# A change to a kernel

A Trainium2 kernel in raw Bass for eight cores. Each change is traced through the code before it is run; then its result is given, and at the end why.

## The inputs

From the reference program:

~~~python
kernel_name = 'mk_seq_postln_d1_jaxref_r4_db0c2b'
~~~

The reference program's inputs, by name, type and shape, before any split over the cores:

~~~text
L0_attn_hidden_states: float32 [2, 2048, 512]
L0_attn_Wq: float32 [512, 512]
L0_attn_bq: float32 [512]
L0_attn_Wk: float32 [256, 512]
L0_attn_bk: float32 [256]
L0_attn_Wv: float32 [256, 512]
L0_attn_bv: float32 [256]
L0_attn_Wo: float32 [512, 512]
L0_attn_bo: float32 [512]
L0_attn_rand_matrix: float32 [16, 32]
L0_ffn_gate_W_packed: int32 [4096, 256]
L0_ffn_gate_scales: float32 [4096, 16]
L0_ffn_up_W_packed: int32 [4096, 256]
L0_ffn_up_scales: float32 [4096, 16]
L0_ffn_down_W_packed: int32 [512, 2048]
L0_ffn_down_scales: float32 [512, 128]
~~~

## The kernel

This version passes the check below.

~~~python
from contextlib import ExitStack
import concourse.bass as bass
from concourse import mybir
ALU = mybir.AluOpType
ACT = mybir.ActivationFunctionType
AX = mybir.AxisListType
F32 = mybir.dt.float32
F16 = mybir.dt.float16
I32 = mybir.dt.int32
U16 = mybir.dt.uint16
U8 = mybir.dt.uint8
F8 = mybir.dt.float8e5
P = 128
CORES = 8
HID = 512
HEADS = 16
KV_HEADS = 8
GROUP = HEADS // KV_HEADS
D = HID // HEADS
E = D // 2
BATCH = 2
SEQ = 2048
TOKENS = BATCH * SEQ
MLP = 4096
TB = TOKENS // CORES
QUARTERS = SEQ // TB
TT = TB // P
KT = HID // P
KVW = KV_HEADS * D
QKV = HID + 2 * KVW
HALF_HEADS = HEADS // 2
HALF_ROWS = TB // 2
QK_JOBS = (KVW + HID) // P
JOBS_OF = (range(0, 4), range(4, 6))
NORM_HEADS = KV_HEADS + HEADS
FIRST_HEADS = KV_HEADS + HALF_HEADS
UNITS = 2 * TT
CH = 512
CHUNKS = MLP // CH
NT = CH // P
UC = 512
UNIT_KINDS = (("hidden", 0), ("hidden", 1), ("hidden", 2), ("down", 0), ("hidden", 3), ("down", 1))
UPC = len(UNIT_KINDS)
ALL_UNITS = CHUNKS * UPC
UW = 2 * UC
WBUF = UPC * 2 * UW
HALVES = ((0, 0), (0, 1), (1, 0))
W_SCALE = 256.0
X1_SCALE = 1024.0
FFN_SCALE = 256.0
INTER_SCALE = 0.25
G_SCALE = X1_SCALE * FFN_SCALE
FP4_BITS = 2.0 ** 14
LN_EPS = 1e-5
NORM_EPS = 1e-6
TWO_PI = 6.283185307179586
HALF_TURN = 3.1415925
ROUND = 1.5 * 2.0 ** 23
GELU_C = 0.7978845608028654
GELU_A = 0.044715
RSQRT_SEED = float(0x5F3759DF - (2 << 23) - (1 << 31))
WARM_UPS = 10
PAIRS = HALF_HEADS * KV_HEADS
SCORE_SCALE = -2.0 * GROUP / D
SCORE_SHIFT = GROUP * E / D / SCORE_SCALE
C_IDENT = 0
C_ONES4 = C_IDENT + P
ONES_AT = FIRST_HEADS - 4
C_SIGN = C_ONES4 + 2 * FIRST_HEADS - 4
C_BIAS = C_SIGN + 1
C_END = C_BIAS + QK_JOBS
BOTH = ((0, HALF_ROWS), (HALF_ROWS, TB))
STEPS = ([(0, lo, hi) for lo, hi in BOTH] + [(c, 0, TB) for c in range(1, CHUNKS - 1)] +
         [(CHUNKS - 1, lo, hi) for lo, hi in BOTH])
TURNS = [(c, nt, lo, hi) for c, lo, hi in STEPS for nt in range(NT)]
LAST = len(TURNS)
def downs_before(turn):
    return sum((hi - lo) // P for _, _, lo, hi in TURNS[:max(turn, 0)])
def last_turn(chunk, row=None):
    return max(t for t, (c, _, lo, hi) in enumerate(TURNS) if c == chunk and (row is None or lo <= row < hi))
def unit_of(chunk, kind, n):
    return chunk * UPC + UNIT_KINDS.index((kind, n))
def units_of_turn(turn):
    return UNIT_PLAN.get(turn, ())
class Own:
    def __init__(self, eng, sem):
        self.eng, self.sem, self.n = eng, sem, 0
    def tick(self, ins):
        ins.then_inc(self.sem, 1)
        self.n += 1
    def wait(self, but=0):
        self.eng.wait_ge(self.sem, self.n - but)
    def done(self, ins):
        self.tick(ins)
        self.wait()
def build(nc, xblk, x_rows, wqkv_d, wo_d, r_d, consts_d, bv_d, bo_d, table_d, codes_d, scales_d, out):
    with ExitStack() as ctx:
        def sb(name, cols, dt=F32):
            return ctx.enter_context(nc.sbuf_tensor(name, [P, cols], dt))
        def sem(name):
            return ctx.enter_context(nc.semaphore(name))
        def carve(t, off, cols, dt=F32):
            size = 2 if t.dtype == F16 else 4
            nbytes = cols * (2 if dt in (F16, U16) else 4)
            v = t[:, off // size:(off + nbytes) // size]
            return v if t.dtype == dt else v.bitcast(dt)
        WCOLS = QKV // 2
        PART = KT * WCOLS
        ZA = sb("zone_a", HALF_HEADS * KV_HEADS * TT * D)
        ZB = sb("zone_b", QK_JOBS * 3 * TB)
        ZC = sb("zone_c", 2 * 2 * PART, F16)
        ZD = sb("zone_d", 4 * HALF_HEADS * KV_HEADS * E)
        W0 = sb("weights_0", WBUF, F16)
        XT = sb("x_transposed", 2 * KT * TB, F16)
        WO = sb("wo_rows", KT * HID)
        XROWS = sb("rows", TT * HID)
        TAB = sb("rotary_table", 2 * TB)
        ANG = sb("angles", 512 + TT * KV_HEADS * E)
        V = sb("values", TT * KVW)
        OT = sb("o_transposed", 2 * KT * P)
        CODES = sb("code_ring", 2 * UC, I32)
        SCL = sb("scale_ring", 2 * UC)
        C8 = sb("codes8", 2 * UC, U8)
        BITS = sb("fp4_bits", 2 * UW, U8)
        SIGN = sb("fp4_sign", UW, U8)
        W32 = sb("weights32", 2 * UW)
        misc_cols = (("cst", C_END), ("rdir", 2 * 4 * E), ("bv", KVW), ("bo", HID), ("norms", TT * NORM_HEADS), ("roots", TB),
                     ("score", UNITS * HALF_HEADS * KV_HEADS), ("stat", 56), ("biases", QK_JOBS), ("scratch", 1),
                     ("turns", 2 * FIRST_HEADS * E))
        MISC = sb("misc", sum(n for _, n in misc_cols))
        part_of, at = {}, 0
        for name, n in misc_cols:
            part_of[name] = MISC[:, at:at + n]
            at += n
        cst, bv, bo, stat = (part_of[n] for n in ("cst", "bv", "bo", "stat"))
        biases, scratch, turns = (part_of[n] for n in ("biases", "scratch", "turns"))
        rdir = part_of["rdir"]
        roots = part_of["roots"]
        norms = [part_of["norms"][:, lo * TT:hi * TT].rearrange("p (t n) -> p t n", t=TT)
                 for lo, hi in ((0, FIRST_HEADS), (FIRST_HEADS, NORM_HEADS))]
        score = part_of["score"].rearrange("p (u n) -> p u n", u=UNITS)
        ident = cst[:, C_IDENT:C_IDENT + P]
        wraw = carve(ZA, 0, 2 * PART).rearrange("p (c k n) -> p c k n", c=2, k=KT)
        xs = carve(ZA, 8 * PART, KT * TB).rearrange("p (k n) -> p k n", k=KT)
        ring32 = [carve(ZB, 8 * TB * k, 2 * TB) for k in range(QK_JOBS)]
        squares = carve(ZB, QK_JOBS * 8 * TB, QK_JOBS * TB).rearrange("p (s n) -> p s n", s=QK_JOBS)
        prod = [carve(z, 0, HALF_HEADS * KV_HEADS * TT * D).rearrange("p (h g t d) -> p h g t d", h=HALF_HEADS,
                                                                    g=KV_HEADS, t=TT) for z in (ZA, ZB)]
        weights = [W0[:, :], carve(ZA, 0, WBUF, F16), carve(ZB, 0, WBUF, F16)]
        wqkv = ZC[:, :].rearrange("p (c h k n) -> p c h k n", c=2, h=2, k=KT)
        zbuf = carve(ZC, 0, 2 * TB).rearrange("p (b n) -> p b n", b=2)
        gelu = carve(ZC, 8 * TB, 2 * TB).rearrange("p (b n) -> p b n", b=2)
        inter32 = carve(ZC, 16 * TB, 2 * TB).rearrange("p (b n) -> p b n", b=2)
        dif = ZD[:, :].rearrange("p (u n) -> p u n", u=4)
        inter = carve(ZD, 0, NT * 2 * TB, F16).rearrange("p (s h n) -> p s h n", s=NT, h=2)
        xt = XT[:, :].rearrange("p (h k n) -> p h k n", h=2, k=KT)
        wo = WO[:, :].rearrange("p (k n) -> p k n", k=KT)
        rows = XROWS[:, :].rearrange("p (t n) -> p t n", t=TT)
        tab = TAB[:, :].rearrange("p (c n) -> p c n", c=2)
        key_angles = ANG[:, 512:].rearrange("p (t n) -> p t n", t=TT)
        warm = carve(V, 0, TB, F16)
        val = V[:, :].rearrange("p (t n) -> p t n", t=TT)
        ot = OT[:, :].rearrange("p (b n) -> p b n", b=2)
        def heads_of(half):
            return 4 * len(JOBS_OF[half])
        def unit_weights(u, half):
            base = ((u % UPC) * 2 + half) * UW
            return weights[(u // UPC) % 3][:, base:base + UW]
        def hidden_weight(c, m, kt, half, nt):
            base = (kt % 2) * UC + (kt // 2 * 2 + m) * P
            return unit_weights(unit_of(c, "hidden", nt), half)[:, base:base + P]
        def down_weight(c, nt, half):
            return unit_weights(unit_of(c, "down", nt // 2), half)[:, (nt % 2) * UC:(nt % 2 + 1) * UC]
        def two(t, n, cols):
            return t[:, (n % 2) * cols:(n % 2 + 1) * cols]
        def by_nibble(v):
            return v.rearrange("p (n c) -> p n c", n=2)
        bank = [ctx.enter_context(nc.psum_tensor(f"bank{b}", [P, 512], F32))[:, :] for b in range(8)]
        job, value_bank, norm_bank = bank[0:4] + bank[0:2], bank[2:4], bank[6]
        feat = (bank[4:6], bank[7:8])
        score_bank = bank[3]
        row_bank = bank[0:2] + bank[6:8]
        gate, up, down = bank[4:6], bank[2:4], row_bank
        x_loaded = [sem(f"x_loaded_{k}") for k in range(KT)]
        wraw_loaded = [[sem(f"wraw_loaded_{c}_{k}") for k in range(KT)] for c in range(2)]
        constants_loaded, table_loaded = sem("constants_loaded"), sem("table_loaded")
        biases_loaded = sem("out_biases_loaded")
        wo_loaded, rows_loaded, rows_biased = sem("wo_loaded"), sem("rows_loaded"), sem("rows_biased")
        codes_loaded = [sem(f"codes_loaded_{b}") for b in range(2)]
        scales_loaded = [sem(f"scales_loaded_{b}") for b in range(2)]
        zeroed = sem("zeroed")
        x_hi, x_lo = sem("x_hi"), sem("x_lo")
        wqkv_hi, wqkv_lo = sem("wqkv_hi"), sem("wqkv_lo")
        prepared = sem("prepared")
        job_ready, rotated = sem("job_ready"), sem("rotated")
        value_ready, value_used = sem("value_ready"), sem("value_used")
        squared = sem("squared")
        norm_summed, norm_ready, norm_turned = sem("norm_summed"), sem("norm_ready"), sem("norm_turned")
        norm_used = sem("norm_inverted")
        feat_ready, feat_used = sem("feat_ready"), sem("feat_used")
        dif_ready, dif_used = sem("dif_ready"), sem("dif_used")
        sin_ready, sin2_ready = sem("sin_ready"), sem("sin2_ready")
        score_ready = sem("score_ready")
        prod_ready, prod_ready_pool = sem("prod_ready"), sem("prod_ready_pool")
        sum_ready = sem("sum_ready")
        ot_ready = sem("ot_ready")
        att_ready, x1_ready, tr_ready = sem("att_ready"), sem("x1_ready"), sem("tr_ready")
        x1_hi, x1_lo = sem("x1_hi"), sem("x1_lo")
        c8_ready, w32_ready = sem("c8_ready"), sem("w32_ready")
        weight_hi, weight_lo = sem("weight_hi"), sem("weight_lo")
        gate_ready, up_ready = sem("gate_ready"), sem("up_ready")
        gate_squared, z_ready, tanh_ready = sem("gate_squared"), sem("z_ready"), sem("tanh_ready")
        inter_ready, inter_hi, inter_lo = sem("inter_ready"), sem("inter_hi"), sem("inter_lo")
        down_ready = sem("down_ready")
        out_ready, out_written = sem("out_ready"), sem("out_written")
        own_sem, own_dq_sem = sem("vector_own"), sem("vector_own_dequant")
        block = ctx.enter_context(nc.Block())
        def ge(eng, semaphore, value):
            if value > 0:
                eng.wait_ge(semaphore, value)
        def raw_score(u):
            if u in POOL_UNITS:
                return score[:, u, :]
            at = DVE_UNITS.index(u)
            return score_bank[:, at * PAIRS:(at + 1) * PAIRS]
        def product_operands(n):
            rt, tt = divmod(n, TT)
            half, quarter = divmod(rt, 2)
            shape = [P, HALF_HEADS // 2, KV_HEADS, D]
            heads = slice(quarter * (HALF_HEADS // 2), (quarter + 1) * (HALF_HEADS // 2))
            return (prod[half][:, heads, :, tt, :],
                    raw_score(half * TT + tt).rearrange("p (h g) -> p h g", g=KV_HEADS)[:, heads, :].unsqueeze(3)
                    .to_broadcast(shape),
                    val[:, tt, :].rearrange("p (g d) -> p g d", d=D).unsqueeze(1).to_broadcast(shape))
        def products_by(pool, below):
            order = [n for step, n in (POOL_ORDER if pool else VECTOR_ORDER) if step == "product"]
            return max(i + 1 for i, n in enumerate(order) if n < below)
        @block.sync
        def _(sp):
            def load_weights(c, k):
                sp.dma_start(wraw[:, c, k, :], wqkv_d[c, k]).then_inc(wraw_loaded[c][k], 16)
            for k in range(KT):
                sp.dma_start(xs[:, k, :], xblk[:, k * TB:(k + 1) * TB]).then_inc(x_loaded[k], 16)
                load_weights(0, k)
            sp.dma_start(cst, consts_d).then_inc(constants_loaded, 16)
            sp.dma_start(rdir, r_d).then_inc(constants_loaded, 16)
            sp.dma_start(TAB[:, :], table_d).then_inc(table_loaded, 16)
            def load_unit(u):
                ge(sp, c8_ready, u - 1)
                sp.dma_start(two(CODES, u, UC), codes_d[u]).then_inc(codes_loaded[u % 2], 16)
                ge(sp, w32_ready, u - 1)
                sp.dma_start(two(SCL, u, UC), scales_d[u]).then_inc(scales_loaded[u % 2], 16)
            for k in range(KT):
                load_weights(1, k)
            load_unit(0)
            sp.dma_start(bv, bv_d.partition_broadcast(P)).then_inc(biases_loaded, 16)
            sp.dma_start(bo, bo_d.partition_broadcast(P)).then_inc(biases_loaded, 16)
            sp.dma_start(rows, x_rows.rearrange("t p n -> p t n")).then_inc(rows_loaded, 16)
            sp.dma_start(WO[:, :], wo_d).then_inc(wo_loaded, 16)
            for u in range(1, ALL_UNITS):
                load_unit(u)
            for rt in range(TT):
                sp.wait_ge(out_ready, rt + 1)
                sp.dma_start(out[rt * P:(rt + 1) * P, :], rows[:, rt, :]).then_inc(out_written, 16)
            sp.wait_ge(out_written, 16 * TT)
        @block.gpsimd
        def _(pool):
            def x_low(k):
                pool.wait_ge(x_hi, k + 1)
                nc.gpsimd.tensor_tensor(xt[:, 1, k, :], xs[:, k, :], xt[:, 0, k, :], ALU.subtract).then_inc(x_lo, 1)
            def rows_bias(rt):
                if rt == 0:
                    pool.wait_ge(biases_loaded, 16 * 2)
                    pool.wait_ge(rows_loaded, 16)
                nc.gpsimd.tensor_tensor(rows[:, rt, :], rows[:, rt, :], bo, ALU.add).then_inc(rows_biased, 1)
            for k in range(KT):
                x_low(k)
            def product(n):
                rt, tt = divmod(n, TT)
                pool.wait_ge(score_ready, POOL_UNITS.index(rt // 2 * TT + tt) + 1)
                pool.wait_ge(value_used, tt // 2 + 1)
                to, scores, values = product_operands(n)
                nc.gpsimd.tensor_tensor(to, scores, values, ALU.mult).then_inc(prod_ready_pool, 1)
            steps = {"rows_bias": rows_bias, "product": product}
            for step, n in POOL_ORDER:
                steps[step](n)
        @block.scalar
        def _(act):
            def weights_high(c, k):
                act.wait_ge(wraw_loaded[c][k], 16)
                nc.scalar.activation(wqkv[:, c, 0, k, :], wraw[:, c, k, :], ACT.Copy, scale=W_SCALE).then_inc(wqkv_hi, 1)
            def square(k):
                act.wait_ge(job_ready, k + 1)
                nc.scalar.activation(squares[:, k, :], job[k], ACT.Square, bias=biases[:, k:k + 1]).then_inc(squared, 1)
            def root(half):
                act.wait_ge(norm_summed, half + 1)
                count = heads_of(half)
                nc.scalar.activation(roots[0:count, :], norm_bank[0:count, :], ACT.Sqrt).then_inc(norm_ready, 1)
            def sine(u):
                act.wait_ge(dif_ready, u + 1)
                nc.scalar.activation(dif[:, u % 4, :], dif[:, u % 4, :], ACT.Sin, scale=HALF_TURN).then_inc(sin_ready, 1)
                act.wait_ge(sin_ready, u + 1)
                nc.scalar.activation(dif[:, u % 4, :], dif[:, u % 4, :], ACT.Square).then_inc(sin2_ready, 1)
            def rescore(u):
                act.wait_ge(dif_used, u + 1)
                nc.scalar.activation(score[:, u, :], score[:, u, :], ACT.Copy,
                                     bias=SCORE_SHIFT).then_inc(score_ready, 1)
            def turned(rt):
                act.wait_ge(sum_ready, rt + 1)
                ge(act, att_ready, rt - 1)
                nc.scalar.activation(ot[:, rt % 2, :], row_bank[rt], ACT.Copy).then_inc(ot_ready, 1)
            def keep_high(rt):
                act.wait_ge(tr_ready, rt + 1)
                nc.scalar.activation(xt[:, 0, :, rt * P:(rt + 1) * P], row_bank[rt].rearrange("p (k n) -> p k n", k=KT),
                                     ACT.Copy, scale=X1_SCALE).then_inc(x1_hi, 1)
            def narrow(u):
                act.wait_ge(codes_loaded[u % 2], 16 * (u // 2 + 1))
                ge(act, w32_ready, u - 1)
                nc.scalar.activation(two(C8, u, UC),
                                     two(CODES, u, UC).bitcast(U8).rearrange("p (n four) -> p n four", four=4)[:, :, 0],
                                     ACT.Copy).then_inc(c8_ready, 1)
            def weight_high(u):
                act.wait_ge(w32_ready, u + 1)
                chunk = u // UPC
                if u % UPC == 0:
                    if chunk == 1:
                        act.wait_ge(sum_ready, TT // 2)
                    elif chunk == 2:
                        act.wait_ge(sum_ready, TT)
                    elif chunk >= 3:
                        act.wait_ge(down_ready, downs_before(last_turn(chunk - 3) + 1))
                nc.scalar.activation(unit_weights(u, 0), two(W32, u, UW), ACT.Copy).then_inc(weight_hi, 1)
            def gate_square(t):
                _, _, lo, hi = TURNS[t]
                act.wait_ge(gate_ready, t + 1)
                ge(act, inter_ready, t - 1)
                nc.scalar.activation(zbuf[:, t % 2, lo:hi], gate[t % 2][:, lo:hi], ACT.Square,
                                     scale=GELU_A ** 0.5 / G_SCALE).then_inc(gate_squared, 1)
            def tanh(t):
                _, _, lo, hi = TURNS[t]
                act.wait_ge(z_ready, t + 1)
                nc.scalar.activation(zbuf[:, t % 2, lo:hi], zbuf[:, t % 2, lo:hi], ACT.Tanh,
                                     scale=GELU_C / G_SCALE).then_inc(tanh_ready, 1)
            def inter_high(t):
                _, nt, lo, hi = TURNS[t]
                act.wait_ge(inter_ready, t + 1)
                ge(act, down_ready, downs_before(t - NT + 1))
                nc.scalar.activation(inter[:, nt, 0, lo:hi], inter32[:, t % 2, lo:hi], ACT.Copy).then_inc(inter_hi, 1)
            for k in range(KT):
                act.wait_ge(x_loaded[k], 16)
                nc.scalar.activation(xt[:, 0, k, :], xs[:, k, :], ACT.Copy).then_inc(x_hi, 1)
                weights_high(0, k)
            steps = {"square": square, "root": root, "sine": sine, "rescore": rescore, "turned": turned,
                     "keep_high": keep_high, "narrow": narrow, "whi": weight_high,
                     "weights_high": lambda k: weights_high(1, k), "prepared": lambda _: act.wait_ge(prepared, 2)}
            for step, n in SCALAR_ORDER:
                steps[step](n)
            for t in range(LAST):
                for step, n in SCALAR_EARLY.get(t, ()):
                    steps[step](n)
                units = units_of_turn(t)
                for u in units:
                    narrow(u)
                gate_square(t)
                for u in units_of_turn(t - 1)[-1:]:
                    weight_high(u)
                tanh(t)
                for step, n in SCALAR_BETWEEN.get(t, ()):
                    steps[step](n)
                inter_high(t)
                for u in units[:-1]:
                    weight_high(u)
        @block.vector
        def _(dve):
            own = Own(dve, own_sem)
            own_dq = Own(dve, own_dq_sem)
            def weights_low(c, k):
                dve.wait_ge(wqkv_hi, c * KT + k + 1)
                nc.vector.scalar_tensor_tensor(wqkv[:, c, 1, k, :], wraw[:, c, k, :], W_SCALE, wqkv[:, c, 0, k, :],
                                               ALU.mult, ALU.subtract).then_inc(wqkv_lo, 1)
            def prepare(_):
                dve.wait_ge(constants_loaded, 16 * 2)
                nc.vector.tensor_scalar(biases, cst[:, C_BIAS:C_END], W_SCALE, None, ALU.mult).then_inc(prepared, 1)
                nc.vector.tensor_scalar(rdir[:, 4 * E:], rdir[:, 4 * E:], cst[:, C_SIGN:C_SIGN + 1], None,
                                        ALU.mult).then_inc(prepared, 1)
                dve.wait_ge(prepared, 2)
            def rotate(k):
                if k == 0:
                    dve.wait_ge(table_loaded, 16)
                dve.wait_ge(squared, k + 1)
                for c in range(2):
                    last = nc.vector.scalar_tensor_tensor(ring32[k][:, c * TB:(c + 1) * TB], job[k], biases[:, k:k + 1],
                                                          tab[:, c, :], ALU.add, ALU.mult)
                last.then_inc(rotated, 1)
            def value(pair):
                if pair == 0:
                    dve.wait_ge(biases_loaded, 16 * 2)
                dve.wait_ge(value_ready, pair + 1)
                nc.vector.scalar_tensor_tensor(
                    val[:, 2 * pair:2 * pair + 2, :], value_bank[pair].rearrange("p (t n) -> p t n", t=2), 1.0 / W_SCALE,
                    bv.unsqueeze(1).to_broadcast([P, 2, KVW]), ALU.mult, ALU.add).then_inc(value_used, 1)
            def norm_inverse(half):
                dve.wait_ge(norm_turned, half + 1)
                r = norms[half]
                own.done(nc.vector.tensor_scalar(
                    r, norm_bank[:, 0:TT * heads_of(half)].rearrange("p (t n) -> p t n", t=TT),
                    NORM_EPS * W_SCALE, TWO_PI, ALU.max, ALU.mult))
                nc.vector.reciprocal(r, r).then_inc(norm_used, 1)
            def normalise(n):
                half, tiles = (0, slice(2 * n, 2 * n + 2)) if n < 2 else (1, slice(0, TT))
                bank_ = feat[half][n % 2]
                count = tiles.stop - tiles.start
                dve.wait_ge(norm_used, half + 1)
                dve.wait_ge(feat_ready, n + 1)
                mine = ANG[:, 0:512] if half == 0 else bank_
                own.done(nc.vector.tensor_tensor(
                    mine.rearrange("p (t h e) -> p t h e", t=count, e=E),
                    bank_.rearrange("p (t h e) -> p t h e", t=count, e=E),
                    norms[half][:, tiles, :].unsqueeze(3).to_broadcast([P, count, heads_of(half), E]), ALU.mult))
                own.done(nc.vector.tensor_scalar(turns, mine, ROUND, None, ALU.add))
                if half == 0:
                    by_tile = [v.rearrange("p (t n) -> p t n", t=count) for v in (turns, mine, bank_)]
                    keys, queries = slice(0, KV_HEADS * E), slice(KV_HEADS * E, FIRST_HEADS * E)
                    own.tick(nc.vector.scalar_tensor_tensor(
                        key_angles[:, tiles, :], by_tile[0][:, :, keys], ROUND, by_tile[1][:, :, keys],
                        ALU.subtract, ALU.subtract))
                    own.tick(nc.vector.scalar_tensor_tensor(
                        by_tile[2][:, :, queries], by_tile[0][:, :, queries], ROUND, by_tile[1][:, :, queries],
                        ALU.subtract, ALU.subtract))
                else:
                    own.tick(nc.vector.scalar_tensor_tensor(mine, turns, ROUND, mine, ALU.subtract, ALU.subtract))
                own.wait()
            def difference(u):
                half, tt = divmod(u, TT)
                ge(dve, dif_used, u - 3)
                if half == 0:
                    queries = feat[0][tt // 2].rearrange("p (t n) -> p t n", t=2)[:, tt % 2, KV_HEADS * E:]
                else:
                    queries = feat[1][0].rearrange("p (t n) -> p t n", t=TT)[:, tt, :]
                shape = [P, HALF_HEADS, KV_HEADS, E]
                nc.vector.tensor_tensor(
                    dif[:, u % 4, :].rearrange("p (h g e) -> p h g e", h=HALF_HEADS, g=KV_HEADS),
                    queries.rearrange("p (h e) -> p h e", e=E).unsqueeze(2).to_broadcast(shape),
                    key_angles[:, tt, :].rearrange("p (g e) -> p g e", e=E).unsqueeze(1).to_broadcast(shape),
                    ALU.subtract).then_inc(dif_ready, 1)
            def scores(u):
                dve.wait_ge(sin2_ready, u + 1)
                if u == DVE_UNITS[0]:
                    dve.wait_ge(value_used, 2)
                nc.vector.tensor_reduce(raw_score(u), dif[:, u % 4, :].rearrange("p (n e) -> p n e", e=E),
                                        AX.X, ALU.add).then_inc(dif_used, 1)
            def product(n):
                rt, tt = divmod(n, TT)
                dve.wait_ge(dif_used, rt // 2 * TT + tt + 1)
                dve.wait_ge(value_used, tt // 2 + 1)
                to, scores, values = product_operands(n)
                nc.vector.scalar_tensor_tensor(to, scores, SCORE_SHIFT, values, ALU.add, ALU.mult).then_inc(prod_ready, 1)
            def inverse_root(half):
                pair = range(2 * half, 2 * half + 2)
                var = stat[:, 24:32].rearrange("p (t two) -> p t two", two=2)[:, pair.start:pair.stop, 1]
                of_pair = lambda base: stat[:, base + pair.start:base + pair.stop]
                y, t, v4 = of_pair(36), of_pair(40), of_pair(32)
                own.done(nc.vector.tensor_scalar(v4, var, LN_EPS, 4.0, ALU.add, ALU.mult))
                own.tick(nc.vector.tensor_scalar(t.bitcast(I32), v4.bitcast(I32), 1, None, ALU.logical_shift_right))
                own.tick(nc.vector.tensor_scalar(of_pair(44), var, LN_EPS, 16.0, ALU.add, ALU.mult))
                own.wait(but=1)
                own.tick(nc.vector.tensor_scalar(y.bitcast(I32), t.bitcast(I32), -1.0, RSQRT_SEED, ALU.mult, ALU.add))
                own.tick(nc.vector.tensor_scalar(of_pair(48), var, LN_EPS, 64.0, ALU.add, ALU.mult))
                own.wait()
                for v in (48, 44, 32):
                    for rt in pair:
                        y, t = stat[:, 36 + rt:37 + rt], stat[:, 40 + rt:41 + rt]
                        if v != 48:
                            own.wait(but=1)
                        own.tick(nc.vector.tensor_scalar(t, y, y, stat[:, v + rt:v + rt + 1], ALU.mult, ALU.mult))
                    for rt in pair:
                        y, t = stat[:, 36 + rt:37 + rt], stat[:, 40 + rt:41 + rt]
                        own.wait(but=1)
                        own.tick(nc.vector.scalar_tensor_tensor(y, t, -3.0, y, ALU.add, ALU.mult))
            def moments(rt, psum, scale):
                own.done(nc.vector.scalar_tensor_tensor(rows[:, rt, :], psum, scale, rows[:, rt, :], ALU.mult, ALU.add))
                own.done(nc.vector.bn_stats(stat[:, 6 * rt:6 * rt + 6], rows[:, rt, :]))
                nc.vector.memset(scratch, 0.0)
                own.done(nc.vector.bn_aggr(stat[:, 24 + 2 * rt:26 + 2 * rt], stat[:, 6 * rt:6 * rt + 6]))
            def standardise(rt):
                return nc.vector.tensor_scalar(rows[:, rt, :], rows[:, rt, :], stat[:, 24 + 2 * rt:25 + 2 * rt],
                                               stat[:, 36 + rt:37 + rt], ALU.subtract, ALU.mult)
            def add_attention(rt):
                dve.wait_ge(rows_biased, rt + 1)
                dve.wait_ge(att_ready, rt + 1)
                moments(rt, row_bank[rt], SCORE_SCALE)
            def first_norm(half):
                inverse_root(half)
                for rt in (2 * half, 2 * half + 1):
                    own.wait(but=1 - rt % 2)
                    standardise(rt).then_inc(x1_ready, 1)
            def second_moments(half):
                pair = (2 * half, 2 * half + 1)
                for rt in pair:
                    t = last_turn(CHUNKS - 1, rt * P)
                    dve.wait_ge(down_ready, downs_before(t) + rt - TURNS[t][2] // P + 1)
                    own.tick(nc.vector.scalar_tensor_tensor(rows[:, rt, :], down[rt], 1.0 / (INTER_SCALE * FFN_SCALE),
                                                            rows[:, rt, :], ALU.mult, ALU.add))
                for rt in pair:
                    own.wait(but=1)
                    own.tick(nc.vector.bn_stats(stat[:, 6 * rt:6 * rt + 6], rows[:, rt, :]))
                for rt in pair:
                    own.wait(but=1)
                    own.tick(nc.vector.bn_aggr(stat[:, 24 + 2 * rt:26 + 2 * rt], stat[:, 6 * rt:6 * rt + 6]))
                own.wait()
            def second_norm(half):
                inverse_root(half)
                for rt in (2 * half, 2 * half + 1):
                    own.wait(but=1 - rt % 2)
                    standardise(rt).then_inc(out_ready, 1)
            def keep_low(rt):
                dve.wait_ge(x1_hi, rt + 1)
                nc.vector.scalar_tensor_tensor(
                    xt[:, 1, :, rt * P:(rt + 1) * P], row_bank[rt].rearrange("p (k n) -> p k n", k=KT), X1_SCALE,
                    xt[:, 0, :, rt * P:(rt + 1) * P], ALU.mult, ALU.subtract).then_inc(x1_lo, 1)
            def decode(u):
                dve.wait_ge(c8_ready, u + 1)
                ge(dve, w32_ready, u - 1)
                pairs = two(C8, u, UC).bitcast(U16)
                bits, sign = two(BITS, u, UW).bitcast(U16), SIGN[:, :].bitcast(U16)
                low, high = slice(0, UC // 2), slice(UC // 2, UC)
                own_dq.tick(nc.vector.tensor_scalar(bits[:, low], pairs, 1, 0x0E0E,
                                                    ALU.logical_shift_left, ALU.bitwise_and))
                own_dq.tick(nc.vector.tensor_scalar(sign[:, low], pairs, 4, 0x8080,
                                                    ALU.logical_shift_left, ALU.bitwise_and))
                own_dq.tick(nc.vector.tensor_scalar(bits[:, high], pairs, 3, 0x0E0E,
                                                    ALU.logical_shift_right, ALU.bitwise_and))
                own_dq.tick(nc.vector.tensor_scalar(sign[:, high], pairs, 0, 0x8080,
                                                    ALU.logical_shift_right, ALU.bitwise_and))
                own_dq.wait()
                own_dq.tick(nc.vector.tensor_tensor(bits, bits, sign, ALU.bitwise_or))
            def rescale(u):
                own_dq.wait()
                dve.wait_ge(scales_loaded[u % 2], 16 * (u // 2 + 1))
                ge(dve, weight_lo, u - 1)
                nc.vector.scalar_tensor_tensor(
                    by_nibble(two(W32, u, UW)), by_nibble(two(BITS, u, UW).bitcast(F8)), FP4_BITS * FFN_SCALE,
                    two(SCL, u, UC).unsqueeze(1).to_broadcast([P, 2, UC]), ALU.mult, ALU.mult).then_inc(w32_ready, 1)
            def dequantise(u):
                decode(u)
                rescale(u)
            def weight_low(u):
                dve.wait_ge(weight_hi, u + 1)
                nc.vector.tensor_tensor(unit_weights(u, 1), two(W32, u, UW), unit_weights(u, 0),
                                        ALU.subtract).then_inc(weight_lo, 1)
            def inter_low(t):
                _, nt, lo, hi = TURNS[t]
                dve.wait_ge(inter_hi, t + 1)
                nc.vector.tensor_tensor(inter[:, nt, 1, lo:hi], inter32[:, t % 2, lo:hi], inter[:, nt, 0, lo:hi],
                                        ALU.subtract).then_inc(inter_lo, 1)
            nc.vector.memset(warm, 0.0).then_inc(zeroed, 1)
            steps = {"rotate": rotate, "value": value, "norm_inverse": norm_inverse, "norm": normalise, "scores": scores,
                     "product": product, "prepare": prepare, "dif": difference,
                     "weights_low_0": lambda k: weights_low(0, k), "weights_low_1": lambda k: weights_low(1, k),
                     "add": add_attention, "ln": first_norm,
                     "keep_low": keep_low, "dq": dequantise, "wlo": weight_low, "ln2_moments": second_moments, "ln2": second_norm}
            for step, n in VECTOR_ORDER:
                steps[step](n)
            for t in range(LAST):
                for step, n in VECTOR_EARLY.get(t, ()):
                    steps[step](n)
                _, _, lo, hi = TURNS[t]
                b = t % 2
                units = units_of_turn(t)
                dve.wait_ge(gate_squared, t + 1)
                nc.vector.scalar_tensor_tensor(zbuf[:, b, lo:hi], zbuf[:, b, lo:hi], 1.0, gate[b][:, lo:hi],
                                               ALU.add, ALU.mult).then_inc(z_ready, 1)
                for u in units[:1]:
                    decode(u)
                for u in units_of_turn(t - 1)[-1:]:
                    weight_low(u)
                dve.wait_ge(tanh_ready, t + 1)
                own.done(nc.vector.scalar_tensor_tensor(gelu[:, b, lo:hi], zbuf[:, b, lo:hi], 1.0, gate[b][:, lo:hi],
                                                        ALU.add, ALU.mult))
                dve.wait_ge(up_ready, t + 1)
                ge(dve, inter_lo, t - 1)
                nc.vector.scalar_tensor_tensor(inter32[:, b, lo:hi], up[b][:, lo:hi], 0.5 * INTER_SCALE / G_SCALE ** 2,
                                               gelu[:, b, lo:hi], ALU.mult, ALU.mult).then_inc(inter_ready, 1)
                for u in units[:1]:
                    rescale(u)
                inter_low(t)
                for u in units[1:]:
                    decode(u)
                    weight_low(u - 1)
                    rescale(u)
            for step, n in VECTOR_EARLY[LAST]:
                steps[step](n)
        @block.tensor
        def _(pe):
            def warm_up(_):
                pe.wait_ge(zeroed, 1)
                for _ in range(WARM_UPS):
                    nc.tensor.matmul(bank[7], warm[:, 0:P], warm, start=True, stop=True)
            def project_heads(part):
                if part == 1:
                    pe.wait_ge(rotated, len(JOBS_OF[0]))
                for kt in range(KT):
                    pe.wait_ge(x_lo, kt + 1)
                    pe.wait_ge(wqkv_lo, part * KT + kt + 1)
                    for k in JOBS_OF[part]:
                        col = (k - JOBS_OF[part].start) * P
                        for a, b in HALVES:
                            last = nc.tensor.matmul(job[k], wqkv[:, part, a, kt, col:col + P], xt[:, b, kt, :],
                                                    start=(kt == 0 and a + b == 0), stop=(kt == KT - 1 and a == 1))
                        if kt == KT - 1:
                            last.then_inc(job_ready, 1)
            def project_values(pair):
                if pair == 0:
                    pe.wait_ge(wqkv_lo, 2 * KT)
                for t in range(2):
                    tile = (2 * pair + t) * P
                    for kt in range(KT):
                        for a, b in HALVES:
                            last = nc.tensor.matmul(value_bank[pair][:, t * KVW:(t + 1) * KVW], xt[:, a, kt, tile:tile + P],
                                                    wqkv[:, 1, b, kt, WCOLS - KVW:],
                                                    start=(kt == 0 and a + b == 0), stop=(kt == KT - 1 and a == 1))
                last.then_inc(value_ready, 1)
            def sum_squares(half):
                if half == 1:
                    pe.wait_ge(norm_used, 1)
                for s in JOBS_OF[half]:
                    pe.wait_ge(squared, s + 1)
                    at = C_ONES4 + ONES_AT - 4 * (s - JOBS_OF[half].start)
                    last = nc.tensor.matmul(norm_bank[0:heads_of(half), :], cst[:, at:at + heads_of(half)],
                                            squares[:, s, :], start=s == JOBS_OF[half].start,
                                            stop=s == JOBS_OF[half].stop - 1)
                last.then_inc(norm_summed, 1)
            def turn_norms(half):
                pe.wait_ge(norm_ready, half + 1)
                count = heads_of(half)
                for tt in range(TT):
                    last = nc.tensor.transpose(norm_bank[:, tt * count:(tt + 1) * count],
                                               roots[0:count, tt * P:(tt + 1) * P], ident[0:count, 0:count])
                last.then_inc(norm_turned, 1)
            def directions(n):
                half, part = divmod(n, 4)
                tiles = range(2 * (part // 2), 2 * (part // 2) + 2) if half == 0 else range(TT)
                jobs = JOBS_OF[0][2 * (part % 2):2 * (part % 2) + 2] if half == 0 else JOBS_OF[1]
                if n == 0:
                    pe.wait_ge(prepared, 2)
                width = 4 * E * len(JOBS_OF[half])
                per_bank = 512 // width
                for s in jobs:
                    pe.wait_ge(rotated, s + 1)
                    for tt in tiles:
                        at = (tt % per_bank) * width + (s - JOBS_OF[half].start) * 4 * E
                        for c in range(2):
                            last = nc.tensor.matmul(feat[half][tt // per_bank][:, at:at + 4 * E],
                                                    ring32[s][:, c * TB + tt * P:c * TB + (tt + 1) * P],
                                                    rdir[:, c * 4 * E:(c + 1) * 4 * E], start=c == 0, stop=c == 1)
                if half == 1 or part % 2:
                    last.then_inc(feat_ready, 1)
            def sum_heads(rt):
                half, quarter = divmod(rt, 2)
                if rt == 0:
                    pe.wait_ge(value_used, 2)
                if rt == 2:
                    pe.wait_ge(norm_ready, 2)
                if rt == 3:
                    pe.wait_ge(dif_ready, UNITS)
                ge(pe, prod_ready, products_by(False, (rt + 1) * TT))
                ge(pe, prod_ready_pool, products_by(True, (rt + 1) * TT))
                for h in range(KT):
                    for g in range(KV_HEADS):
                        last = nc.tensor.matmul(
                            row_bank[rt].rearrange("p (k h j) -> p k h j", k=KT, h=KT)[:, :, h, :],
                            prod[half][:, quarter * KT + h, g, :, :].rearrange("p t d -> p (t d)"), ident,
                            start=(g == 0), stop=(g == KV_HEADS - 1))
                last.then_inc(sum_ready, 1)
            def project_o(rt):
                if rt == 0:
                    pe.wait_ge(wo_loaded, 16)
                pe.wait_ge(ot_ready, rt + 1)
                for kt in range(KT):
                    last = nc.tensor.matmul(row_bank[rt], ot[:, rt % 2, kt * P:(kt + 1) * P], wo[:, kt, :],
                                            start=kt == 0, stop=kt == KT - 1)
                last.then_inc(att_ready, 1)
            def turn_x1(rt):
                pe.wait_ge(x1_ready, rt + 1)
                for kt in range(KT):
                    lo = (kt // 2) * 2 * P + kt % 2
                    last = nc.tensor.transpose(row_bank[rt][:, kt * P:(kt + 1) * P], rows[:, rt, lo:lo + 2 * P - 1:2], ident)
                last.then_inc(tr_ready, 1)
            def hidden(ps, m, t):
                c, nt, lo, hi = TURNS[t]
                for kt in range(KT):
                    for a, h in HALVES:
                        last = nc.tensor.matmul(ps[:, lo:hi], hidden_weight(c, m, kt, a, nt), xt[:, h, kt, lo:hi],
                                                start=(kt == 0 and a + h == 0), stop=(kt == KT - 1 and a == 1))
                return last
            def down_product(t):
                c, nt, lo, hi = TURNS[t]
                pe.wait_ge(weight_lo, unit_of(c, "down", nt // 2) + 1)
                pe.wait_ge(inter_lo, t + 1)
                for rt in range(lo // P, hi // P):
                    for a, h in HALVES:
                        last = nc.tensor.matmul(down[rt], inter[:, nt, a, rt * P:(rt + 1) * P], down_weight(c, nt, h),
                                                start=(c == 0 and nt == 0 and a + h == 0),
                                                stop=(c == CHUNKS - 1 and nt == NT - 1 and a == 1))
                    last.then_inc(down_ready, 1)
            steps = {"warm": warm_up, "heads": project_heads, "values": project_values, "norms": sum_squares, "turn_norms": turn_norms,
                     "directions": directions, "sum": sum_heads, "project_o": project_o, "turn_x1": turn_x1}
            for step, n in TENSOR_ORDER:
                steps[step](n)
            for t in range(LAST):
                for step, n in TENSOR_EARLY.get(t, ()):
                    steps[step](n)
                c, nt, lo, hi = TURNS[t]
                pe.wait_ge(weight_lo, unit_of(c, "hidden", nt) + 1)
                if nt == 0:
                    pe.wait_ge(x1_lo, hi // P)
                if t == 0:
                    pe.wait_ge(dif_ready, UNITS)
                if t == 1:
                    ge(pe, prod_ready, products_by(False, 4 * TT))
                ge(pe, inter_ready, t - 1)
                hidden(gate[t % 2], 0, t).then_inc(gate_ready, 1)
                hidden(up[t % 2], 1, t).then_inc(up_ready, 1)
                for step, n in TENSOR_BETWEEN.get(t, ()):
                    steps[step](n)
                if t >= 2:
                    down_product(t - 2)
            down_product(LAST - 2)
            down_product(LAST - 1)
POOL_TILES = (0, 1)
POOL_UNITS = tuple(u for u in range(UNITS) if u % TT in POOL_TILES)
DVE_UNITS = tuple(u for u in range(UNITS) if u % TT not in POOL_TILES)
POOL_ORDER = [("rows_bias", 0), ("rows_bias", 1), ("rows_bias", 2), ("rows_bias", 3), ("product", 0), ("product", 4),
              ("product", 1), ("product", 5), ("product", 8), ("product", 12), ("product", 9), ("product", 13)]
SCALAR_ORDER = ([("prepared", 0)] + [("weights_high", k) for k in range(KT)] +
                [("square", 0), ("square", 1), ("square", 2), ("square", 3), ("narrow", 0), ("root", 0), ("whi", 0),
                 ("sine", 0), ("sine", 1), ("sine", 2), ("rescore", 0), ("sine", 3), ("rescore", 1),
                 ("square", 4), ("square", 5), ("narrow", 1), ("root", 1), ("sine", 4),
                 ("sine", 5), ("rescore", 4), ("turned", 0), ("sine", 6), ("rescore", 5), ("sine", 7),
                 ("turned", 1), ("whi", 1), ("narrow", 2),
                 ("keep_high", 0), ("keep_high", 1), ("whi", 2), ("narrow", 3), ("turned", 2),
                 ("whi", 3), ("narrow", 4), ("turned", 3), ("whi", 4), ("narrow", 5)])
SCALAR_EARLY = {1: [("whi", 5)]}
SCALAR_BETWEEN = {2: [("keep_high", 2), ("keep_high", 3)]}
VECTOR_ORDER = ([("weights_low_0", k) for k in range(KT)] + [("prepare", 0)] + [("weights_low_1", k) for k in range(KT)] +
                [("rotate", k) for k in range(4)] + [("dq", 0)] +
                [("norm_inverse", 0), ("norm", 0), ("dif", 0), ("dif", 1), ("wlo", 0), ("norm", 1), ("dif", 2),
                 ("scores", 0), ("dif", 3), ("value", 0), ("scores", 1), ("value", 1), ("scores", 2), ("product", 2),
                 ("rotate", 4), ("rotate", 5), ("product", 6), ("scores", 3),
                 ("product", 3), ("product", 7), ("norm_inverse", 1),
                 ("norm", 2), ("dif", 4), ("dif", 5), ("dif", 6), ("dif", 7), ("scores", 4), ("scores", 5),
                 ("scores", 6), ("product", 10), ("product", 14), ("scores", 7), ("product", 11), ("product", 15),
                 ("dq", 1), ("add", 0), ("wlo", 1), ("add", 1), ("ln", 0), ("dq", 2), ("keep_low", 0), ("keep_low", 1),
                 ("wlo", 2), ("dq", 3), ("wlo", 3), ("dq", 4), ("wlo", 4), ("dq", 5)])
VECTOR_EARLY = {0: [("add", 2)], 1: [("wlo", 5), ("add", 3)], 2: [("ln", 1)],
                3: [("keep_low", 2), ("keep_low", 3)], LAST - 1: [("ln2_moments", 0)],
                LAST: [("ln2", 0), ("ln2_moments", 1), ("ln2", 1)]}
TENSOR_ORDER = ([("warm", 0), ("heads", 0), ("norms", 0), ("directions", 0), ("turn_norms", 0), ("directions", 1),
                 ("directions", 2), ("directions", 3), ("values", 0), ("values", 1), ("heads", 1), ("norms", 1),
                 ("turn_norms", 1), ("directions", 4), ("sum", 0), ("sum", 1), ("project_o", 0), ("project_o", 1),
                 ("sum", 2), ("turn_x1", 0), ("turn_x1", 1), ("sum", 3), ("project_o", 2)])
TENSOR_EARLY = {1: [("project_o", 3)]}
TENSOR_BETWEEN = {3: [("turn_x1", 2), ("turn_x1", 3)]}
FIRST_UNITS = 6
UNIT_PLAN = {}
for _turn in range(LAST):
    _next = FIRST_UNITS + sum(len(v) for v in UNIT_PLAN.values())
    _count = 0 if _turn < 4 else 1 if _turn < 2 * NT or _turn % 2 else 2
    UNIT_PLAN[_turn] = tuple(range(_next, min(_next + _count, ALL_UNITS)))
ROW_SHAPE = (BATCH, TT, HEADS // TT, QUARTERS, SEQ // HEADS // QUARTERS, HID)
def by_token(a):
    n = a.shape[-1]
    return a.reshape(-1, TB // 16, 4, TT, n).transpose(0, 3, 2, 1, 4).reshape(-1, TB, n)
def host_constants():
    import numpy as np
    c = np.zeros((P, C_END), np.float32)
    c[:, C_IDENT:C_IDENT + P] = np.eye(P, dtype=np.float32)
    for h in range(4):
        c[D * h:D * h + D, C_ONES4 + ONES_AT + h] = 1.0
    c[:, C_SIGN] = np.where(np.arange(P) % D < E, 1.0, -1.0)
    inv = np.float32(1.0) / np.power(np.float32(10000.0), np.arange(0, D, 2, dtype=np.float32) / np.float32(D))
    freqs = np.arange(SEQ, dtype=np.float32)[:, None] * inv.astype(np.float32)[None, :]
    emb = by_token(np.concatenate([freqs, freqs], axis=-1).astype(np.float64))
    tab = np.stack([np.cos(emb), np.sin(emb)]).astype(np.float32)
    tab = np.tile(tab.transpose(1, 3, 0, 2), (1, 4, 1, 1)).reshape(QUARTERS, P, 2 * TB)
    return c, tab
def kernel(**inputs):
    import numpy as np
    import concourse.bacc as bacc
    from concourse.bass_utils import run_bass_kernel_spmd
    a = {k.split("_", 1)[1]: np.asarray(val) for k, val in inputs.items()}
    x = a["attn_hidden_states"].reshape(TOKENS, HID)
    consts, tables = host_constants()
    consts[:, C_BIAS:C_BIAS + 2] = a["attn_bk"].reshape(2, P).T
    consts[:, C_BIAS + 2:C_END] = a["attn_bq"].reshape(4, P).T
    rt = a["attn_rand_matrix"].T
    rdir = np.zeros((P, 2, 4 * E), np.float32)
    for h in range(4):
        rdir[D * h:D * h + D, 0, h * E:(h + 1) * E] = rt
        rdir[D * h:D * h + D, 1, h * E:(h + 1) * E] = np.concatenate([rt[E:], rt[:E]])
    x_rows = x.reshape(ROW_SHAPE).transpose(0, 3, 1, 2, 4, 5).reshape(CORES, TT, P, HID)
    wqkv = np.concatenate([a["attn_Wk"], a["attn_Wq"], a["attn_Wv"]])
    wqkv = wqkv.T.reshape(KT, P, 2, QKV // 2).transpose(2, 0, 1, 3)
    wo = a["attn_Wo"].T.reshape(KT, P, HID).transpose(1, 0, 2).reshape(P, KT * HID)
    xblk = by_token(x).transpose(0, 2, 1)
    xblk = xblk.reshape(CORES, KT, P, TB).transpose(0, 2, 1, 3).reshape(CORES, P, KT * TB)
    order = np.arange(CH).reshape(2, P, 2).transpose(0, 2, 1).reshape(CH)
    blocks_of = np.arange(2 * P).reshape(2, P) // E
    codes = np.empty((CHUNKS, UPC, P, UC), np.int32)
    scales = np.empty((CHUNKS, UPC, P, UC), np.float32)
    for c in range(CHUNKS):
        for u, (kind, n) in enumerate(UNIT_KINDS):
            if kind == "hidden":
                picked = c * CH + order[n * P:(n + 1) * P]
                both = [(a[f"ffn_{name}_W_packed"][picked], a[f"ffn_{name}_scales"][picked]) for name in ("gate", "up")]
                codes[c, u] = np.stack([w.reshape(P, 2, P) for w, _ in both], 2).transpose(3, 1, 2, 0).reshape(P, UC)
                scales[c, u] = np.stack([s[:, blocks_of] for _, s in both], 2).transpose(3, 1, 2, 0).reshape(P, UC)
            else:
                codes[c, u] = a["ffn_down_W_packed"][:, c * 2 * P + n * P:][:, :P].T
                scales[c, u] = a["ffn_down_scales"][:, c * CH // 32:][:, blocks_of[n]].T
    codes = codes.reshape(ALL_UNITS, P, UC)
    scales = scales.reshape(ALL_UNITS, P, UC)
    shared = {"wqkv": wqkv, "wo": wo, "rdir": rdir.reshape(P, 8 * E), "consts": consts, "bv": a["attn_bv"],
              "bo": a["attn_bo"], "codes": codes, "scales": scales}
    shared = {k: np.ascontiguousarray(val) for k, val in shared.items()}
    in_maps = [dict(shared, xblk=np.ascontiguousarray(xblk[i]), x_rows=np.ascontiguousarray(x_rows[i]),
                    table=np.ascontiguousarray(tables[i % QUARTERS])) for i in range(CORES)]
    nc = bacc.Bacc("TRN2", target_bir_lowering=False, num_devices=CORES)
    names = ("xblk", "x_rows", "wqkv", "wo", "rdir", "consts", "bv", "bo", "table", "codes", "scales")
    args = [nc.dram_tensor(k, in_maps[0][k].shape, mybir.dt.from_np(in_maps[0][k].dtype), kind="ExternalInput").ap()
            for k in names]
    out = nc.dram_tensor("out", (TB, HID), F32, kind="ExternalOutput").ap()
    build(nc, *args, out)
    r = run_bass_kernel_spmd(nc, in_maps, core_ids=list(range(CORES)))
    y = np.stack([r.results[i]["out"] for i in range(CORES)])
    y = y.reshape(BATCH, QUARTERS, TT, HEADS // TT, SEQ // HEADS // QUARTERS, HID)
    return y.transpose(0, 2, 3, 1, 4, 5).reshape(BATCH, SEQ, HID)
~~~

## The check

Each version is built for the chip and then run in the instruction-level simulator with its race detector on. The run must end, and the outputs must be finite and agree with the reference within bounds. A version can fail by a data race, a semaphore race, a deadlock, NaN or inf, wrong values, a read of memory that it has not written, or a refusal by the build. The simulator fills memory that was never written with NaN and refuses most reads of bytes that still belong to an earlier tile.

## Change 1, to the kernel above

~~~diff
--- before.py
+++ after.py
@@ -734,8 +734,8 @@
               ("product", 1), ("product", 5), ("product", 8), ("product", 12), ("product", 9), ("product", 13)]
 SCALAR_ORDER = ([("prepared", 0)] + [("weights_high", k) for k in range(KT)] +
                 [("square", 0), ("square", 1), ("square", 2), ("square", 3), ("narrow", 0), ("root", 0), ("whi", 0),
-                 ("sine", 0), ("sine", 1), ("sine", 2), ("rescore", 0), ("sine", 3), ("rescore", 1),
-                 ("square", 4), ("square", 5), ("narrow", 1), ("root", 1), ("sine", 4),
+                 ("sine", 0), ("sine", 1), ("sine", 2), ("rescore", 0), ("square", 4), ("square", 5), ("sine", 3), ("rescore", 1),
+                 ("narrow", 1), ("root", 1), ("sine", 4),
                  ("sine", 5), ("rescore", 4), ("turned", 0), ("sine", 6), ("rescore", 5), ("sine", 7),
                  ("turned", 1), ("whi", 1), ("narrow", 2),
                  ("keep_high", 0), ("keep_high", 1), ("whi", 2), ("narrow", 3), ("turned", 2),
@@ -745,8 +745,8 @@
 VECTOR_ORDER = ([("weights_low_0", k) for k in range(KT)] + [("prepare", 0)] + [("weights_low_1", k) for k in range(KT)] +
                 [("rotate", k) for k in range(4)] + [("dq", 0)] +
                 [("norm_inverse", 0), ("norm", 0), ("dif", 0), ("dif", 1), ("wlo", 0), ("norm", 1), ("dif", 2),
-                 ("scores", 0), ("dif", 3), ("value", 0), ("scores", 1), ("value", 1), ("scores", 2), ("product", 2),
-                 ("rotate", 4), ("rotate", 5), ("product", 6), ("scores", 3),
+                 ("scores", 0), ("dif", 3), ("rotate", 4), ("rotate", 5), ("scores", 1), ("value", 0), ("scores", 2), ("value", 1),
+                 ("product", 2), ("product", 6), ("scores", 3),
                  ("product", 3), ("product", 7), ("norm_inverse", 1),
                  ("norm", 2), ("dif", 4), ("dif", 5), ("dif", 6), ("dif", 7), ("scores", 4), ("scores", 5),
                  ("scores", 6), ("product", 10), ("product", 14), ("scores", 7), ("product", 11), ("product", 15),
@@ -756,7 +756,7 @@
                 3: [("keep_low", 2), ("keep_low", 3)], LAST - 1: [("ln2_moments", 0)],
                 LAST: [("ln2", 0), ("ln2_moments", 1), ("ln2", 1)]}
 TENSOR_ORDER = ([("warm", 0), ("heads", 0), ("norms", 0), ("directions", 0), ("turn_norms", 0), ("directions", 1),
-                 ("directions", 2), ("directions", 3), ("values", 0), ("values", 1), ("heads", 1), ("norms", 1),
+                 ("directions", 2), ("directions", 3), ("heads", 1), ("values", 0), ("values", 1), ("norms", 1),
                  ("turn_norms", 1), ("directions", 4), ("sum", 0), ("sum", 1), ("project_o", 0), ("project_o", 1),
                  ("sum", 2), ("turn_x1", 0), ("turn_x1", 1), ("sum", 3), ("project_o", 2)])
 TENSOR_EARLY = {1: [("project_o", 3)]}
~~~

### Trace

1. The hunks in order.
   - `SCALAR_ORDER`: `("square", 4)` and `("square", 5)` move ahead of `("sine", 3)` and `("rescore", 1)`. They touch `squares`, banks 0 and 1 (`job[4]`, `job[5]`), `job_ready` and `squared`.
   - `VECTOR_ORDER`: `rotate` 4 and 5 move before `scores` 1. The tail becomes `scores 1, value 0, scores 2, value 1, product 2, product 6, scores 3`. It touches `ring32[4..5]`, `val`, banks 0 to 3, `rotated`, `value_used` and `dif_used`.
   - `TENSOR_ORDER`: `("heads", 1)` moves before `values` 0 and 1. It touches banks 0 to 3, `job_ready` and `value_ready`.

2. Scalar hunk. Does `square(4)` at its new place wait on something behind it? It runs `act.wait_ge(job_ready, k + 1)`, value 5. The increments for jobs 4 and 5 come from `project_heads(1)`, which waits for `rotated` 4, `x_lo` 4 and `wqkv_lo` up to 8. All are produced by steps ahead of this place: `rotate` 0 to 3, both `weights_low` runs and the Pool `x_low` loop. Ahead of it on the scalar engine, `rescore(0)` needs `dif_used` 1 from `scores(0)`, which needs `sin2_ready` 1 from `sine(0)`. `sine(2)` needs `dif_ready` 3, and `dif 2` precedes `scores 0`. None of these needs `square(4)`, so it is reached.

3. Tensor hunk, memory side. Can `heads(1)` overwrite banks 0 and 1 too early? `pe.wait_ge(rotated, len(JOBS_OF[0]))` is 4, and each `rotate(k)` waited for `squared` k+1, so both readers of jobs 0 and 1 are finished. Can `values` 0 and 1 overwrite banks 2 and 3 while jobs 2 and 3 are read? `directions(3)` covers jobs 2 and 3 with `pe.wait_ge(rotated, s + 1)`, reaching 4, and `heads(1)` repeats that wait. Those banks are free as well. `heads(1)` itself touches neither of them, so the exchange loses no protection there.

4. Vector hunk, `rotate` 4 and 5. `rotate(4)` waits `squared` 5, which `square(4)` supplies after `rescore(0)`, and `rescore(0)` follows `scores(0)`. In the vector list `scores(0)` and `dif 3` stand before `rotate 4`, so there is no cycle. `ring32[4]` lies in `ZB` at byte 8·512·4 and up, apart from `squares`, and `prod[1]` is not written at this stage. After `rotate 5`, `scores(1)` waits `sin2_ready` 2, which `sine(1)` has already given.

5. Vector hunk, `value(0)`. It waits `biases_loaded` 32 and `value_ready` 1. PE reaches `values 0` after `heads 1`, whose waits were met in step 2. `val` tiles 0 and 1 are written over `warm`, whose reads by the warm-up matmuls precede `value_ready` on PE, where matmuls complete in program order. `value_used` becomes 1.

6. Vector hunk, `scores(2)` before `value(1)`. What does `scores(2)` wait for? `POOL_TILES = (0, 1)` with TT = 4 and UNITS = 8 gives `DVE_UNITS` = (2, 3, 6, 7), so `DVE_UNITS[0]` is 2. The code says:
   `if u == DVE_UNITS[0]: dve.wait_ge(value_used, 2)`.
   For u = 2 the condition holds. The only increment of `value_used` is the `.then_inc(value_used, 1)` in `value(pair)`, run once for pair 0 and once for pair 1, both on the vector queue. At this place only `value(0)` has been issued and the count is 1. `value(1)` is the next list entry, behind the blocked wait. Can any other engine lift the count? Pool only waits for it in `product`, and PE only in `sum_heads(0)`. Nothing else increments it, so the vector engine stays at value_used = 1 against 2.

7. Does the rest stop too? PE passes `values 1` (no wait on `value_used`), then `norms 1`, which has `norm_used` 1 and `squared` 6, and `turn_norms 1` once `root(1)` runs. `directions 4` needs `rotated` 6, which exists. It then stops in `sum_heads(0)` at `pe.wait_ge(value_used, 2)`. Scalar passes `sine 3`, `rescore 1`, `narrow 1` and `root 1`, then stops at `sine(4)`, for which `dif_ready` 5 is missing. Pool runs `product` 0, for which `value_used` 1 suffices, but `product(4)` needs `POOL_UNITS.index(4) + 1` = 3 of `score_ready`, and only 2 will arrive.

8. Could a race be met before the stop? Pool `product(0)` writes `prod[0]`, which lies in `ZA` over `wraw` and `xs`. It waits `value_used` 1, which follows `value_ready`, and that follows `pe.wait_ge(wqkv_lo, 2 * KT)` and the `x_lo` waits of `heads`. The last readers of `ZA` are thus finished. PE writing bank 3 in `values 1` meets no vector access, because `scores(2)` is blocked ahead of its write. Banks 0 and 1 are read by `square` and `rotate` 4 and 5 only after `job_ready`. No earlier fault appears.

9. Weighing: the swap puts `scores(2)` before the only instruction that can satisfy its wait on the same in-order queue. This is certain on every schedule, and nothing in steps 2 to 5 or 8 fails before it. The forecast is a deadlock, with the vector engine waiting for `value_used` 2 and the others stopped behind it.

Verdict before the run: it deadlocks (chance of passing: 2 in 100).

### Result

The version deadlocked.

~~~text
DeadlockException: Deadlock detected!
simulate(): machine quiescent with 19 timeline(s) still parked — deadlock:
  core 0 I-1057: parked on SemWait { wait: SyncWait { sync_type: semaphore, id: 131, ant_name: Some("value_used"), wait_mode: sem_ge_imm, wait_value: Some(2), wait_reg: None }, receive_overhead_ns: 7 }
  core 0 I-2609: parked on SemWait { wait: SyncWait { sync_type: semaphore, id: 131, ant_name: Some("value_used"), wait_mode: sem_ge_imm, wait_value: Some(2), wait_reg: None }, receive_overhead_ns: 12 }
  core 0 I-297: parked on SemWait { wait: SyncWait { sync_type: semaphore, id: 143, ant_name: Some("score_ready"), wait_mode: sem_ge_imm, wait_value: Some(3), wait_reg: None }, receive_overhead_ns: 8 }
  core 0 I-378: parked on SemWait { wait: SyncWait { sync_type: semaphore, id: 139, ant_name: Some("dif_ready"), wait_mode: sem_ge_imm, wait_value: Some(5), wait_reg: None }, receive_overhead_ns: 8 }
[cut]
~~~

## Trying a fix

Step 6 found this fault: I-1057 and I-2609 both want `value_used` 2, likely `scores(2)` and `sum_heads(0)`, while `score_ready` 3 and `dif_ready` 5 are step 7's stops. The repair must issue `value(1)` before `scores(2)`, keeping the early `rotate` steps; bank 3 needs the wait kept.

~~~diff
--- before.py
+++ after.py
@@ -746,5 +746,5 @@
                 [("rotate", k) for k in range(4)] + [("dq", 0)] +
                 [("norm_inverse", 0), ("norm", 0), ("dif", 0), ("dif", 1), ("wlo", 0), ("norm", 1), ("dif", 2),
-                 ("scores", 0), ("dif", 3), ("rotate", 4), ("rotate", 5), ("scores", 1), ("value", 0), ("scores", 2), ("value", 1),
+                 ("scores", 0), ("dif", 3), ("rotate", 4), ("rotate", 5), ("scores", 1), ("value", 0), ("value", 1), ("scores", 2),
                  ("product", 2), ("product", 6), ("scores", 3),
                  ("product", 3), ("product", 7), ("norm_inverse", 1),
~~~

`value(1)` needs only `value_ready` 2, which `values 1` on PE gives without any vector step behind it. `value_used` then reaches 2, and `scores(2)` overwrites bank 3 after its read. The order of products is unchanged, so `products_by` returns the same counts. The remaining risk is a fault beyond the old stop, such as `sum_heads(0)` rewriting bank 0, but `directions 4` has waited for `rotated` 6 and `norms 1` for `squared` 6. A pass is very likely. Chance of passing: 96 in 100.

The patched version passed the check.

The run confirms that `value(1)` ahead of `scores(2)` lets every engine finish, and that no race on banks 0 to 3 was hidden behind the stop; the patched version was not run on a chip. This cures the fault and adds no wait. It gives up one exchange of the change; all other moves stay, though none was tested alone. Both `value` steps before `("scores", 1)` would also put the increments first; that order was not run.

## Why change 1 failed

The deciding rule comes from the code: an in-order queue must not wait for an increment that only its own later instruction gives. The Trainium skill's PSUM page calls the VectorE queue strict FIFO, so a chip would hang too (not run). Before the change, `("value", 1)` stood ahead of `("scores", 2)`, and the wait put the write of `score_bank` after the read of `value_bank[1]`, both `bank[3]`.

The trace in hindsight. The forecast was right, and step 6 decided it with the correct count of 1 against 2.

Step 7 is false in "`product(4)` needs `POOL_UNITS.index(4) + 1` = 3". For n = 4, `divmod(4, 4)` gives rt = 1, tt = 0, so the unit is 0 and the wait is 1. Pool passes products 0, 4, 1 and 5. It parks at `product(8)`, where rt = 2 gives unit 4 and the wait of 3.

The stall that step 7 gives for the scalar engine, at `sine(4)`, holds. The patched version passed, which bears out that steps 2 to 5 and 8 missed no second fault in the moves that it keeps.

To carry over. When a hand-written per-engine order list is permuted, evaluate the conditional waits inside each step that moved or that another step passed. Check that no increment they need comes only later on the same queue, or on another queue only behind a wait that this queue meets later.
